# A change to a kernel

A Trainium2 kernel in raw Bass. Each change is traced through the code before it is run; then its result is given, and at the end why.

## The inputs

From the reference program:

~~~python
kernel_name = 'mk_gnn_resnorm_d1_gnn_r8_15c3ff'
~~~

The reference program's inputs, by name, type and shape:

~~~text
x: float32 [1250, 768]
src: int32 [41250]
dst: int32 [41250]
edge_weight1: float32 [41250, 1]
L0_gnn_W_ah: float32 [768, 768]
L0_gnn_b_ah: float32 [768]
L0_gnn_W0: float32 [768, 768]
L0_gnn_a_src0: float32 [4, 192]
L0_gnn_a_dst0: float32 [4, 192]
L0_gnn_b0: float32 [768]
L0_gnn_W1: float32 [768, 768]
L0_gnn_a_src1: float32 [4, 192]
L0_gnn_a_dst1: float32 [4, 192]
L0_gnn_b1: float32 [768]
L0_gnn_W2: float32 [768, 768]
L0_gnn_a_src2: float32 [4, 192]
L0_gnn_a_dst2: float32 [4, 192]
L0_gnn_b2: float32 [768]
L0_gnn_W_out: float32 [2304, 768]
L0_gnn_b_out: float32 [768]
~~~

## The kernel

This version passes the check below. Parts that the changes do not touch are left out, as marked.

~~~python
from contextlib import ExitStack
import concourse.bass as bass
from concourse import mybir
N, D = 1250, 768
LAYERS, HEADS = 3, 4
C = D // HEADS
EDGES = 41250
SLOPE = 0.2
EPS = 1e-05
PT = 125
NT = N // PT
KP = 128
KT = D // KP
LH = LAYERS * HEADS
CK = 3
CHUNKS = EDGES // (PT * CK)
FIELD = 7
DSLOTS = 4
SPARE = 8
AHEAD = CHUNKS + SPARE
BANK = 512
COLS = [(c, min(BANK, N - c)) for c in range(0, N, BANK)]
GROUPS = [(g, min(4, NT - g)) for g in range(0, NT, 4)]
HALF = D // 2
HW = C + 1
PAIRS = LH // 2
HI_FIRST = 3
HEAD_START = 5
FEAT = 6
EARLY = 2
U_AT = 3
PK = 2 * C // KP
OK = LAYERS * KT
PSLOTS = 4
XSLOTS = 2
VSLOTS = 5
NOBODY = -3.0e38
HUGE = 1.0e30
def gnn_program(nc, x, src, dst, W_ah, b_ah, W_all, a_all, b_all, W_out, b_out, out):
    f32, f32r, f16, bf16, i32 = mybir.dt.float32, mybir.dt.float32r, mybir.dt.float16, mybir.dt.bfloat16, mybir.dt.int32
    ALU, ACT, AX = mybir.AluOpType, mybir.ActivationFunctionType, mybir.AxisListType
    ds = bass.ds
    h_dram = nc.dram_tensor("h_dram", (LH, N, C), f32).ap()
    as_dram = nc.dram_tensor("as_dram", (LH, N), f32).ap()
    u_dram = nc.dram_tensor("u_dram", (2 * LH, N), f32).ap()
    xs_dram = nc.dram_tensor("xs_dram", (NT, KP, OK, PT), f32).ap()
    with ExitStack() as ctx:
        def sb(name, shape, dt=f32):
            return ctx.enter_context(nc.sbuf_tensor(name, shape, dt))
        def sem(name):
            return ctx.enter_context(nc.semaphore(name))
        at = {}
        def region(name, words):
            at[name] = -(-nc.sbuf_base // 32) * 32
            return sb(name, [128, words])
        R_CNT = region("R_CNT", NT * N + 4)
        R_CNTT = region("R_CNTT", NT * N + 4)
        R_SMALL = region("R_SMALL", 4072)
        R_HOUT = region("R_HOUT", 2 * D)
        R_X1 = region("R_X1", 7592)
        R_W = region("R_W", OK * D)
        assert at["R_SMALL"] == at["R_CNTT"] + 4 * (NT * N + 4)
        def rounded(name, region, start, shape):
            return nc.alloc_sbuf_tensor_at(name, [128, *shape], f32r, offset=at[region] + 4 * start)
        def view(region, start, rows, shape, dt=f32):
            size = 1
            for s in shape:
                size *= s
            words = size * (2 if dt in (f16, bf16) else 4) // 4
            v = region[0:rows, start:start + words]
            if dt != f32:
                v = v.bitcast(dt)
            names = "abcd"[:len(shape)]
            if len(shape) > 1:
                v = v.rearrange(f"p ({' '.join(names)}) -> p {' '.join(names)}",
                                **dict(zip(names[1:], shape[1:])))
            return v, start + words
# ... lines 78 to 83 left out
        reach, o = view(R_X1, o, CHUNKS, (4, NT))
        blkpos, o = view(R_X1, o, CHUNKS, (2, NT))
        chunkno, o_dist = view(R_X1, o, CHUNKS, (2,))
        x1T, _ = view(R_X1, 0, KP, (KT, N))
        xin, _ = view(R_CNTT, 0, PT, (NT, D))
        Wv, o = view(R_SMALL, 0, KP, (VSLOTS, D))
        Wa, _ = view(R_SMALL, o, KP, (2, C), bf16)
        W_ah_sb, o = view(R_W, 0, KP, (KT, D))
        xT, _ = view(R_W, o, KP, (KT, N))
        W_sb, _ = view(R_W, 0, KP, (LAYERS, KT, D))
        Wo_sb, _ = view(R_W, 0, KP, (OK, D))
        src1h, o = view(R_SMALL, 0, PT, (CK, N), f16)
        dst1h, o = view(R_SMALL, o, PT, (2, CK, 128), f16)
        diag, o = view(R_SMALL, o, PT, (2 * N - PT + 1,), f16)
        nodes, _ = view(R_SMALL, o, PT, (N,), f16)
        dist, _ = view(R_X1, o_dist, PT, (DSLOTS, CK, PT))
        asB, o = view(R_SMALL, 0, PT, (2, N))
        masked, _ = view(R_SMALL, o, PT, (2, N), bf16)
        z, _ = view(R_SMALL, 2 * N, PT, (2, NT, LH))
        uB, o = view(R_CNT, 0, PT, (2, 2, N))
        expo, o = view(R_CNT, o, PT, (XSLOTS, N))
        prob, _ = view(R_CNT, o, PT, (PSLOTS, N))
        hB, _ = view(R_SMALL, 0, PT, (2, NT, HW))
        att, o = view(R_X1, 0, PT, (NT, 2 * C))
        xsT, _ = view(R_X1, o, KP, (PK, N))
        Wo_hi = rounded("Wo_hi", "R_CNTT", 0, (OK, D))
        Wo_lo = rounded("Wo_lo", "R_W", 0, (OK, D))
        xs_first, _ = view(R_CNT, 0, KP, (OK, PT))
        xs_raw = [view(R_CNT, 9508, KP, (OK, PT))[0], view(R_CNT, 2 * N, KP, (OK, PT))[0]]
        xs_hi = [rounded("xs_hi0", "R_X1", 0, (OK, PT)), rounded("xs_hi1", "R_CNT", 5000, (OK, PT))]
        xs_lo = [rounded("xs_lo0", "R_X1", 2256, (OK, PT)), rounded("xs_lo1", "R_CNT", 5000 + 2256, (OK, PT))]
        xres, _ = view(R_HOUT, 0, PT, (2, D))
        yt, o = view(R_SMALL, OK * D - NT * N - 4, PT, (2, D))
        boB, _ = view(R_SMALL, o, PT, (D,))
        yo, _ = view(R_X1, 2 * 2256, PT, (2, D))
        h_outs, _ = view(R_HOUT, 0, 128, (2, D))
        h_out = h_outs[0:PT]
        aB = h_outs
        ident = sb("ident", [128, 128])
        ident16 = diag[:, N - PT:N]
        zero16 = diag[:, 0:PT]
        before = sb("before", [NT, NT])
        u_place = sb("u_place", [128, NT * 2 * LH])
        u = u_place[0:PT].rearrange("p (t h) -> p t h", t=NT)
        V = u_place[:, 0:KT * 2 * LH].rearrange("p (k h) -> p k h", k=KT)
        asad = sb("asad", [PT, NT, 2 * LH])
        s08 = sb("s08", [PT, NT, LH])
        s02 = sb("s02", [PT, NT, LH])
        amax = sb("amax", [PT, NT, LH])
        asadT = h_outs[0:2 * LH].rearrange("p a f -> p (a f)")[:, 0:N]
        b_ah_sb = sb("b_ah_sb", [KP, KT])
        b_all_sb = sb("b_all_sb", [KP, OK])
        b_pair = sb("b_pair", [KP, PK])
        rsum = sb("rsum", [PT, 2, NT])
        rinv = sb("rinv", [PT, 2, NT])
        ab = sb("ab", [NT, 3])
        row = sb("row", [1, 3, NT], i32)
        table = sb("table", [1, NT], i32)
        stats = sb("stats", [PT, 2, 6])
        mv = sb("mv", [PT, 2, 2])
        rstd = sb("rstd", [PT, 2, 2])
        epsc = sb("epsc", [PT, 1])
        uT, _ = view(R_SMALL, 0, 2 * LH, (N,))
        ps = ctx.enter_context(nc.psum_tensor("ps", [128, 8 * BANK], f32))
        bank = lambda b: ps[:, b * BANK:(b + 1) * BANK]
        def out_at(q, t):
            return t * 256 + (3 * BANK if q == 1 and t >= 4 else 0)
        OWN_FIRST = list(range(4, NT)) + list(range(4))
        names = """edges_in x_in wah_in small_in consts_made edges_f edgesT_ps edgesT_sb reach_sb reachT_ps
            ab_sb rows_ps table_sb xT_ps xT_even xT_odd dst_ready dist_done onehot_ready onehot_free acc_ready acc_free
            v_made x1_ps x1_sb asad_ps asadT_ps asadT_sb as_stored
            cntT_ps cntT_sb masked_done max_made mask_ready scores_ready b_pair_sb uT_ps uT_sb u_stored
            w_in h_ps h_sb x_ready exp_done p_ready p_used hB_ones
            rsum_sb rinv_sb out_evac attT_ps attT_sb xs_stored xs_free u_used wo_in
            first_early first_late bo_in wo_hi wo_used wo_lo xs_hi xs_lo res_used y_ps y_sum stat_done std_done yo_ready chain pchain amax_done""".split()
        S = {n: sem(n) for n in names}
        asB_in = [sem("asB_in0"), sem("asB_in1")]
        h_stored = [sem("h_stored0"), sem("h_stored1")]
        uB_in = [sem("uB_in0"), sem("uB_in1")]
        hB_in = [sem("hB_in0"), sem("hB_in1")]
        xs_in = [sem("xs_in0"), sem("xs_in1")]
        res_in = [sem("res_in0"), sem("res_in1")]
        a_in = [sem(f"a_in{l}") for l in range(LAYERS)]
        wv_in = [sem(f"wv_in{i}") for i in range(VSLOTS)]
        out_stored = [sem("out_stored0"), sem("out_stored1")]
        block = ctx.enter_context(nc.Block())
        def chunks_of(eng, b):
            v = eng.value_load(table[0:1, ds(b, 1)], min_val=SPARE << 2 * FIELD,
                               max_val=(AHEAD + CHUNKS * NT + 1 << 2 * FIELD) - 1)
            n = 1 << FIELD
            return eng.snap(v % n), eng.snap(v // n % n), eng.snap(v // (n * n))
        @block.sync
        def _(sp):
            sp.dma_start(e_int[:, 0], dst.rearrange("(c k e) -> c k e", k=CK, e=PT)).then_inc(S["edges_in"], 16)
            sp.dma_start(e_int[:, 1], src.rearrange("(c k e) -> c k e", k=CK, e=PT)).then_inc(S["edges_in"], 16)
            sp.dma_start(xin, x.rearrange("(t p) f -> p t f", p=PT)).then_inc(S["x_in"], 16)
            sp.dma_start(W_ah_sb, W_ah.rearrange("(k p) f -> p k f", p=KP)).then_inc(S["wah_in"], 16)
            sp.dma_start(b_ah_sb[:], b_ah).then_inc(S["small_in"], 16)
            sp.dma_start(b_all_sb[:], b_all).then_inc(S["small_in"], 16)
            sp.wait_ge(S["acc_ready"], NT)
            for l in range(LAYERS):
                if l > 0:
                    sp.wait_ge(S["v_made"], 2 * HEADS * KT * l)
                sp.dma_start(aB.rearrange("p w f -> p (w f)"),
                             a_all[l:l + 1].rearrange("l w f -> l (w f)").broadcast_to((KP, 2 * D))).then_inc(a_in[l], 16)
                for k in range(KT):
# ... lines 190 to 200 left out
                    for hh in range(2):
                        sp.dma_start(asB[:, hh], as_dram[hh:hh + 1].broadcast_to((PT, N))).then_inc(asB_in[hh], 16)
                if l + 1 < LAYERS:
                    sp.wait_ge(S["w_in"], 16 * (l + 1))
            for hh in range(2, LH):
                sp.wait_ge(S["max_made"], NT * (hh - 1))
                sp.dma_start(asB[:, hh % 2], as_dram[hh:hh + 1].broadcast_to((PT, N))).then_inc(asB_in[hh % 2], 16)
            sp.wait_ge(S["uT_sb"], len(GROUPS))
            sp.dma_start(u_dram, uT).then_inc(S["u_stored"], 16)
            sp.wait_ge(S["u_stored"], 16)
            uu = u_dram.rearrange("(w h) n -> h w n", w=2)
            def load_u(p, q):
                sp.dma_start(uB[:, q], uu[ds(2 * p + q, 1)].broadcast_to((PT, 2, N))).then_inc(uB_in[q], 16)
            def load_h(p, q):
                sp.dma_start(hB[:, q, :, 0:C], h_dram[ds(2 * p + q, 1)].rearrange("o (t n) c -> n (o t) c", n=PT)
                             ).then_inc(hB_in[q], 16)
            for q in range(2):
                load_u(0, q)
            sp.wait_ge(h_stored[0], 16 * (NT // 2 + 1))
            sp.wait_ge(h_stored[1], 16 * (NT // 2 + 1))
            sp.wait_ge(S["hB_ones"], 1)
            for q in range(2):
                load_h(0, q)
            sp.wait_ge(h_stored[0], 16 * (LAYERS * NT // 2 + 1))
            sp.wait_ge(h_stored[1], 16 * (LAYERS * NT // 2 + 1))
            with sp.Fori(1, PAIRS) as p:
                for q in range(2):
                    sp.wait_ge(S["u_used"], 2 * p + q - 1)
                    load_u(p, q)
                    sp.wait_ge(S["p_used"], PSLOTS + NT * (2 * p + q - 1))
                    load_h(p, q)
            early = OK - PK
            sp.wait_ge(S["xs_stored"], 16 * PK * (PAIRS - 1))
            sp.wait_ge(S["u_used"], LH - 1)
            sp.dma_start(xs_first[:, 0:early], xs_dram[0, :, 0:early]).then_inc(S["first_early"], 16)
            def load_xs(t):
                if t >= 3:
                    sp.wait_ge(S["xs_hi"], t - 2)
                    sp.wait_ge(S["xs_lo"], t - 2)
                sp.dma_start(xs_raw[t % 2], xs_dram[t]).then_inc(xs_in[t % 2], 16)
            def load_res(t):
                if t >= 2:
                    sp.wait_ge(S["res_used"], t - 1)
                sp.dma_start(xres[:, t % 2], x[t * PT:(t + 1) * PT]).then_inc(res_in[t % 2], 16)
            def store(t):
                sp.wait_ge(S["yo_ready"], t + 1)
                sp.dma_start(out[t * PT:(t + 1) * PT], yo[:, t % 2]).then_inc(out_stored[t % 2], 16)
            for t in range(2):
                load_res(t)
            sp.wait_ge(S["p_used"], PSLOTS + LH * NT)
            sp.dma_start(boB, b_out.broadcast_to((PT, D))).then_inc(S["bo_in"], 16)
            sp.wait_ge(S["xs_stored"], 16 * PK * PAIRS)
            load_xs(1)
            sp.dma_start(xs_first[:, early:OK], xs_dram[0, :, early:OK]).then_inc(S["first_late"], 16)
            load_xs(2)
            for t in range(3, NT):
                load_xs(t)
                load_res(t - 1)
                store(t - 3)
            load_res(NT - 1)
            for t in range(NT - 3, NT):
                store(t)
            sp.wait_ge(out_stored[0], 16 * (NT // 2))
            sp.wait_ge(out_stored[1], 16 * (NT // 2))
        @block.gpsimd
        def _(pool):
            n = [0]
            def link(ins):
                n[0] += 1
                ins.then_inc(S["pchain"], 1)
                pool.wait_ge(S["pchain"], n[0])
            link(nc.gpsimd.memset(ident[:], 0.0))
            link(nc.gpsimd.affine_select(out=ident[:], in_=ident[:], compare_op=ALU.not_equal, fill=1.0,
                                         base=0, pattern=[[-1, 128]], channel_multiplier=1))
            link(nc.gpsimd.memset(before[:], 1.0))
            link(nc.gpsimd.affine_select(out=before[:], in_=before[:], compare_op=ALU.is_gt, fill=0.0,
                                         base=0, pattern=[[1, NT]], channel_multiplier=-1))
            link(nc.gpsimd.memset(diag, 0.0))
            link(nc.gpsimd.tensor_copy(ident16, ident[0:PT, 0:PT]))
            link(nc.gpsimd.iota(nodes, pattern=[[1, N]], base=0, channel_multiplier=0,
                                allow_small_or_imprecise_dtypes=True))
            link(nc.gpsimd.iota(blkpos[:, 0], pattern=[[PT, NT]], base=0, channel_multiplier=0,
                                allow_small_or_imprecise_dtypes=True))
            link(nc.gpsimd.iota(blkpos[:, 1], pattern=[[PT, NT]], base=PT - 1, channel_multiplier=0,
                                allow_small_or_imprecise_dtypes=True))
# ... lines 286 to 290 left out
            nc.gpsimd.memset(hB[:, :, :, C:HW], 1.0).then_inc(S["hB_ones"], 1)
            pool.wait_ge(S["p_used"], PSLOTS + NT)
            pool.dma_start(Wo_sb, W_out.rearrange("(k p) f -> p k f", p=KP)).then_inc(S["wo_in"], 16)
            pool.sem_inc(S["xs_free"], 1)
            with pool.Fori(0, PAIRS) as p:
                for k in range(PK):
                    pool.wait_ge(S["attT_sb"], 9 * p + 3 * k + 4)
                    pool.dma_start(xs_dram.rearrange("t p k n -> p k t n")[:, ds(PK * p + k, 1)],
                                   xsT[:, k].rearrange("p (o t n) -> p o t n", o=1, n=PT)).then_inc(S["xs_stored"], 16)
                pool.wait_ge(S["xs_stored"], 16 * PK * (p + 1))
                pool.sem_inc(S["xs_free"], 1)
        @block.scalar
        def _(act):
# ... lines 304 to 306 left out
            def distances(b, c, g):
                act.wait_ge(S["dst_ready"], g + 1)
                act.wait_ge(S["edgesT_sb"], 2)
                for k in range(CK):
                    nc.scalar.activation(dist[:, ds(g % DSLOTS, 1), k], nodes[:, ds(b * PT, PT)].rearrange("p (o n) -> p o n", o=1),
                                         ACT.Abs, bias=edgeT[:, 0, k, ds(c, 1)], scale=-1.0).then_inc(S["dist_done"], 1)
# ... lines 313 to 325 left out
            def counts_out(b2, half):
                act.wait_ge(S["acc_ready"], 2 * b2 + half + 1)
                nc.scalar.copy(cnt[:, ds(2 * b2 + half, 1)],
                               ps[0:PT, half * 3 * BANK:half * 3 * BANK + N].rearrange("p (o n) -> p o n", o=1)
                               ).then_inc(S["acc_free"], 1)
            act.sem_inc(S["dist_done"], CK * AHEAD)
# ... lines 332 to 339 left out
            for i in range(0, KT * len(GROUPS), 2):
                k, (g, w) = i // len(GROUPS), GROUPS[i % len(GROUPS)]
                act.wait_ge(S["xT_ps"], i + 1)
                nc.scalar.copy(xT[:, k, g * PT:(g + w) * PT], bank(4 + i % 4)[:, 0:w * PT]).then_inc(S["xT_even"], 1)
            act.wait_ge(S["small_in"], 32)
            for step in range(KT * KT):
                if step < NT * len(GROUPS):
                    j, (g, w) = step // len(GROUPS), GROUPS[step % len(GROUPS)]
                    act.wait_ge(S["cntT_ps"], step + 1)
                    nc.scalar.copy(cntT[:, j, g * PT:(g + w) * PT], bank(6 + step % 2)[0:PT, 0:w * PT]
                                   ).then_inc(S["cntT_sb"], 1)
                if step % KT == KT - 1:
                    m = step // KT
                    act.wait_ge(S["x1_ps"], m + 1)
                    o = (m % 2) * 3 * BANK
                    nc.scalar.activation(x1T[:, m], ps[:, o:o + N], ACT.Relu, bias=b_ah_sb[:, m:m + 1]
                                         ).then_inc(S["x1_sb"], 1)
            act.wait_ge(S["v_made"], 2 * HEADS * KT * LAYERS)
            act.wait_ge(S["asadT_ps"], 1)
            nc.scalar.copy(asadT, ps[0:2 * LH, 0:N]).then_inc(S["asadT_sb"], 1)
            act.wait_ge(S["as_stored"], 16)
            act.wait_ge(S["asad_ps"], 1)
            act.sem_inc(h_stored[0], 16)
            act.sem_inc(h_stored[1], 16)
            def h_tile(l, t):
                act.wait_ge(S["h_ps"], NT * l + t + 1)
                act.wait_ge(h_stored[t % 2], 16 * (NT // 2 * l + t // 2 + 1))
                nc.scalar.copy(h_out[:, t % 2].rearrange("p (c f) -> p c f", c=2),
                               ps[0:PT, (t % 2) * 2 * BANK:(t % 2 + 1) * 2 * BANK]
                               .rearrange("p (c f) -> p c f", c=2)[:, :, 0:HALF]).then_inc(S["h_sb"], 1)
                act.wait_ge(S["h_sb"], NT * l + t + 3)
                act.dma_start(h_dram.rearrange("(l h) n c -> n l h c", l=LAYERS)[t * PT:(t + 1) * PT, ds(l, 1)],
                              h_out[:, t % 2].rearrange("p (o h c) -> p o h c", o=1, h=HEADS)
                              ).then_inc(h_stored[t % 2], 16)
            def exp_tile(p, r):
                p, r = p + r // (2 * NT), r % (2 * NT)
                n = 2 * NT * p + r
                act.wait_ge(S["x_ready"], n + 1)
                act.wait_ge(S["p_used"], n + 1)
                act.wait_ge(S["scores_ready"], 1)
                nc.scalar.activation(prob[:, r % PSLOTS], expo[:, r % XSLOTS], ACT.Exp,
                                     bias=s02[:, r % NT, ds(2 * p + r // NT, 1)]).then_inc(S["exp_done"], 1)
            act.sem_inc(S["exp_done"], XSLOTS)
            act.sem_inc(S["out_evac"], NT + 1)
            act.sem_inc(S["attT_sb"], 1)
            with act.Fori(0, LAYERS - 1) as l:
                for t in range(NT):
                    h_tile(l, t)
            for t in range(NT):
                h_tile(LAYERS - 1, t)
                if t >= NT - PSLOTS // 2:
                    exp_tile(0, 2 * (t - (NT - PSLOTS // 2)))
                    exp_tile(0, 2 * (t - (NT - PSLOTS // 2)) + 1)
                if t == U_AT:
                    for i, (g, w) in enumerate(GROUPS):
                        act.wait_ge(S["uT_ps"], i + 1)
                        nc.scalar.copy(uT[:, g * PT:(g + w) * PT], bank(5 + i)[0:2 * LH, 0:w * PT]
                                       ).then_inc(S["uT_sb"], 1)
            def head_out(p, q):
                act.wait_ge(S["rinv_sb"], 2 * p + q + 1)
                if q == 0:
                    act.wait_ge(S["attT_ps"], 9 * p + 1)
                for t in range(NT):
                    o = out_at(q, t)
                    nc.scalar.activation(att[:, t, q * C:(q + 1) * C], ps[0:PT, o:o + C], ACT.Copy,
                                         scale=rinv[:, q, t:t + 1]).then_inc(S["out_evac"], 1)
            def features(p, k):
                if k == 0:
                    act.wait_ge(S["xs_free"], p + 1)
                    nc.scalar.copy(b_pair[:], b_all_sb[:, ds(PK * p, PK)]).then_inc(S["b_pair_sb"], 1)
                    act.wait_ge(S["b_pair_sb"], p + 1)
                for i, (g, w) in enumerate(GROUPS):
                    act.wait_ge(S["attT_ps"], 9 * p + 3 * k + i + 2)
                    nc.scalar.activation(xsT[:, k, g * PT:(g + w) * PT], bank(5 + i)[:, 0:w * PT], ACT.Relu,
                                         bias=b_pair[:, k:k + 1]).then_inc(S["attT_sb"], 1)
            def pair(p, last):
                for r in range(NT, 2 * NT if last else 3 * NT):
                    exp_tile(p, r)
                    if r == NT + EARLY:
                        head_out(p, 0)
                    if r == 2 * NT + EARLY:
                        head_out(p, 1)
                    if not last and r >= 3 * NT - PK:
                        features(p, r - (3 * NT - PK))
                if last:
                    act.wait_ge(S["p_ready"], LH * NT)
                    act.wait_ge(S["wo_in"], 16)
                    for k in range(HI_FIRST):
                        round_wo(k)
                    head_out(p, 1)
                    for k in range(PK):
                        features(p, k)
            def round_wo(k):
                nc.scalar.copy(Wo_hi[:, k], Wo_sb[:, k]).then_inc(S["wo_hi"], 1)
            for r in range(PSLOTS, NT):
                exp_tile(0, r)
            with act.Fori(0, PAIRS - 1) as p:
                pair(p, False)
            pair(PAIRS - 1, True)
            for k in range(HI_FIRST, OK):
                round_wo(k)
            for t in range(NT):
                if t + 1 < NT:
                    if t >= 2:
                        act.wait_ge(S["y_ps"], t)
                    act.wait_ge(xs_in[(t + 1) % 2], 16 * (t // 2 + 1))
                    nc.scalar.copy(xs_hi[(t + 1) % 2][:], xs_raw[(t + 1) % 2]).then_inc(S["xs_hi"], 1)
                act.wait_ge(S["stat_done"], t + 1)
                nc.scalar.activation(rstd[:, t % 2, 0:1], mv[:, t % 2, 1:2], ACT.Sqrt, bias=epsc[:, 0:1]).then_inc(S["std_done"], 1)
        @block.vector
        def _(dve):
            n = [0]
            def link(ins):
                n[0] += 1
                ins.then_inc(S["chain"], 1)
                dve.wait_ge(S["chain"], n[0])
            nc.vector.memset(epsc[:], EPS)
            dve.wait_ge(S["edges_in"], 32)
            link(nc.vector.tensor_copy(e_f[:, 0], e_int[:, 0]))
            nc.vector.tensor_copy(e_f[:, 1], e_int[:, 1]).then_inc(S["edges_f"], 1)
            link(nc.vector.tensor_reduce(span[:, 0:1], e_f[:, 0], axis=AX.XY, op=ALU.min))
            link(nc.vector.tensor_reduce(span[:, 1:2], e_f[:, 0], axis=AX.XY, op=ALU.max))
            dve.wait_ge(S["consts_made"], 1)
            link(nc.vector.tensor_scalar(reach[:, 0], blkpos[:, 1], span[:, 0:1], None, ALU.is_ge))
            link(nc.vector.tensor_scalar(reach[:, 1], blkpos[:, 0], span[:, 1:2], None, ALU.is_le))
            link(nc.vector.tensor_tensor(reach[:, 0], reach[:, 0], reach[:, 1], ALU.mult))
            link(nc.vector.tensor_scalar(reach[:, 2], reach[:, 0], chunkno[:, 0:1], None, ALU.mult))
            nc.vector.tensor_scalar(reach[:, 3], reach[:, 0], chunkno[:, 1:2], None, ALU.mult).then_inc(S["reach_sb"], 1)
            nc.vector.memset(edgeT[:, 0, :, CHUNKS:CHUNKS + 2], -1.0)
            for which in range(2):
                dve.wait_ge(S["edgesT_ps"], which + 1)
                nc.vector.tensor_copy(edgeT[:, which, :, 0:CHUNKS], bank(which)[0:PT, 0:CK * CHUNKS]
                                      .rearrange("p (k c) -> p k c", k=CK)).then_inc(S["edgesT_sb"], 1)
            dve.wait_ge(S["reachT_ps"], 1)
            link(nc.vector.tensor_reduce(ab[:, 0:2], bank(2)[0:NT, 0:256].rearrange("p (w c) -> p w c", w=2)[:, :, 0:CHUNKS],
                                         axis=AX.X, op=ALU.max))
            link(nc.vector.tensor_scalar(ab[:, 0:1], ab[:, 0:1], 1.0, None, ALU.max))
# ... lines 477 to 541 left out
            link(nc.vector.tensor_scalar(z[:, 1], ad, SLOPE, None, ALU.mult))
            link(nc.vector.tensor_tensor(u[:, :, 0:LH], ad, z[:, 0], ALU.subtract))
            link(nc.vector.tensor_tensor(u[:, :, LH:2 * LH], z[:, 1], z[:, 0], ALU.subtract))
            dve.sem_inc(S["amax_done"], 1)
            def exponent_tile(p, r):
                p, r = p + r // (2 * NT), r % (2 * NT)
# ... lines 548 to 555 left out
                if r % NT == NT - 1:
                    dve.wait_ge(S["x_ready"], n + 1)
                    dve.sem_inc(S["u_used"], 1)
            def weight_tile(p, r):
                p, r = p + r // (2 * NT), r % (2 * NT)
                dve.wait_ge(S["exp_done"], 2 * NT * p + r + XSLOTS + 1)
                nc.vector.scalar_tensor_tensor(out=prob[:, r % PSLOTS], in0=prob[:, r % PSLOTS], scalar=HUGE,
                                               in1=cntT[:, r % NT], op0=ALU.min, op1=ALU.mult
                                               ).then_inc(S["p_ready"], 1)
            def invert(p, q):
                dve.wait_ge(S["p_used"], 2 * NT * p + NT * (q + 1) + PSLOTS)
                dve.wait_ge(S["out_evac"], NT * (2 * p + q + 1) + 1)
                for t0, t1 in ((0, 4), (4, NT)):
                    o = out_at(q, t0)
                    ins = nc.vector.tensor_scalar(rsum[:, q, t0:t1], ps[0:PT, o:o + (t1 - t0) * 256]
                                                  .rearrange("p (t w) -> p t w", w=256)[:, :, C], 1e-16, None, ALU.add)
                ins.then_inc(S["rsum_sb"], 1)
                dve.wait_ge(S["rsum_sb"], 2 * p + q + 1)
                nc.vector.reciprocal(rinv[:, q], rsum[:, q]).then_inc(S["rinv_sb"], 1)
            def pair(p, last):
                for r in range(EARLY + 1, (2 * NT if last else 2 * NT + EARLY + 1)):
                    if not (last and r + XSLOTS >= 2 * NT):
                        exponent_tile(p, r + XSLOTS)
                    weight_tile(p, r)
                    if r == NT + EARLY:
                        invert(p, 0)
                invert(p, 1)
            for r in range(XSLOTS):
                exponent_tile(0, r)
            for r in range(EARLY + 1):
                exponent_tile(0, r + XSLOTS)
                weight_tile(0, r)
            with dve.Fori(0, PAIRS - 1) as p:
                pair(p, False)
            pair(PAIRS - 1, True)
            def rest_wo(k):
                dve.wait_ge(S["wo_hi"], k + 1)
                dve.wait_ge(S["wo_used"], k + 1)
                nc.vector.tensor_tensor(Wo_lo[:, k], Wo_sb[:, k], Wo_hi[:, k].bitcast(f32), ALU.subtract
                                        ).then_inc(S["wo_lo"], 1)
            def rest_xs(t):
                dve.wait_ge(S["xs_hi"], t)
                nc.vector.tensor_tensor(xs_lo[t % 2][:], xs_raw[t % 2], xs_hi[t % 2][:].bitcast(f32), ALU.subtract
                                        ).then_inc(S["xs_lo"], 1)
            for k in range(OK - PK):
                rest_wo(k)
            rest_xs(1)
            for k in range(OK - PK, OK):
                rest_wo(k)
            dve.wait_ge(S["bo_in"], 16)
            for t in range(NT):
                i = t % 2
                if 2 <= t + 1 < NT:
                    rest_xs(t + 1)
                dve.wait_ge(S["y_ps"], t + 1)
                y_ps = ps[0:PT, (1 - i) * 2 * BANK:(2 - i) * 2 * BANK].rearrange("p (c f) -> p c f", c=2)[:, :, 0:HALF]
                ins = nc.vector.tensor_tensor(yt[:, i].rearrange("p (c f) -> p c f", c=2), y_ps,
                                              boB.rearrange("p (c f) -> p c f", c=2), ALU.add)
                ins.then_inc(S["y_sum"], 1)
                dve.wait_ge(S["y_sum"], t + 1)
                dve.wait_ge(res_in[i], 16 * (t // 2 + 1))
                nc.vector.scalar_tensor_tensor(out=yt[:, i], in0=yt[:, i], scalar=0.0, in1=xres[:, i],
                                               op0=ALU.max, op1=ALU.add).then_inc(S["res_used"], 1)
                dve.wait_ge(S["res_used"], t + 1)
                for c in range(2):
                    ins = nc.vector.bn_stats(stats[:, c], yt[:, i, c * HALF:(c + 1) * HALF])
                link(ins)
                nc.vector.bn_aggr(mv[:, i], stats[:].rearrange("p c s -> p (c s)")).then_inc(S["stat_done"], 1)
                dve.wait_ge(S["std_done"], t + 1)
                link(nc.vector.reciprocal(rstd[:, i, 1:2], rstd[:, i, 0:1]))
                if t >= 2:
                    dve.wait_ge(out_stored[i], 16 * (t // 2))
                nc.vector.tensor_scalar(yo[:, i], yt[:, i], mv[:, i, 0:1], rstd[:, i, 1:2], ALU.subtract,
                                        ALU.mult).then_inc(S["yo_ready"], 1)
        @block.tensor
        def _(pe):
            mm = nc.tensor.matmul
            pe.wait_ge(S["consts_made"], 1)
            pe.wait_ge(S["edges_f"], 1)
            for which in range(2):
                for k in range(CK):
                    ins = nc.tensor.transpose(bank(which)[0:PT, k * CHUNKS:(k + 1) * CHUNKS], e_f[:, which, k],
# ... lines 638 to 644 left out
            pe.wait_ge(S["ab_sb"], 1)
            mm(bank(3)[0:1, 0:NT], ab[:, 0:1], ident[0:NT, 0:NT], start=True, stop=True)
            mm(bank(3)[0:1, NT:2 * NT], ab[:, 1:2], ident[0:NT, 0:NT], start=True, stop=True)
            mm(bank(3)[0:1, 2 * NT:3 * NT], ab[:, 2:3], before[:], start=True, stop=False)
            mm(bank(3)[0:1, 2 * NT:3 * NT], ab[:, 0:1], ident[0:NT, 0:NT], start=False, stop=True).then_inc(S["rows_ps"], 1)
            pe.wait_ge(S["table_sb"], 1)
            pe.wait_ge(S["edgesT_sb"], 2)
            pe.sem_inc(S["onehot_free"], CK * AHEAD + CK)
            pe.sem_inc(S["acc_free"], 2)
            with pe.Fori(0, NT // 2) as b2:
                for half in range(2):
                    b = 2 * b2 + half
                    acc = ps[0:PT, half * 3 * BANK:half * 3 * BANK + N]
                    first, end, ahead = chunks_of(pe, b)
                    pe.wait_ge(S["acc_free"], b + 1)
                    for o, w in COLS:
                        mm(acc[:, o:o + w], ident16, diag[:, ds((N - PT) - b * PT + o, w)], start=True, stop=False,
                           skip_group_check=True)
                    with pe.Fori(first, end) as c:
                        g = ahead + c
                        pe.wait_ge(S["dst_ready"], g + 1 + DSLOTS)
                        for k in range(CK):
                            pe.wait_ge(S["onehot_ready"], CK * g + k + 1)
                            for o, w in COLS:
                                ins = mm(acc[:, o:o + w],
                                         dst1h[:, ds(g % 2, 1), k, 0:PT].rearrange("p o n -> p (o n)"),
                                         src1h[:, k, o:o + w], start=False, stop=False, skip_group_check=True)
                            ins.then_inc(S["onehot_free"], 1)
                    for o, w in COLS:
                        ins = mm(acc[:, o:o + 2], zero16, diag[:, 0:2], start=False, stop=True,
                                 skip_group_check=True)
                    ins.then_inc(S["acc_ready"], 1)
            pe.wait_ge(S["x_in"], 16)
            pe.wait_ge(S["acc_free"], 2 + NT)
            for i in range(KT * len(GROUPS)):
                k, (g, w) = i // len(GROUPS), GROUPS[i % len(GROUPS)]
                if i >= 4:
                    pe.wait_ge(S["xT_odd" if i % 2 else "xT_even"], (i - 4) // 2 + 1)
                for t in range(w):
                    ins = nc.tensor.transpose(bank(4 + i % 4)[:, t * PT:(t + 1) * PT],
# ... lines 685 to 689 left out
            for m in range(KT):
                if m >= 2:
                    pe.wait_ge(S["x1_sb"], m - 1)
                for k in range(KT):
                    for o, w in COLS:
                        oo = (m % 2) * 3 * BANK + o
                        ins = mm(ps[:, oo:oo + w], W_ah_sb[:, k, m * KP:(m + 1) * KP], xT[:, k, o:o + w],
                                 start=(k == 0), stop=(k == KT - 1))
                    if k == KT - 1:
# ... lines 699 to 710 left out
            for k in range(KT):
                for o, w in COLS:
                    ins = mm(ps[0:2 * LH, o:o + w], V[:, k], x1T[:, k, o:o + w], start=(k == 0), stop=(k == KT - 1))
            ins.then_inc(S["asadT_ps"], 1)
            pe.wait_ge(S["cntT_sb"], NT * len(GROUPS))
# ... lines 716 to 720 left out
            pe.sem_inc(S["h_sb"], 2)
            pe.sem_inc(S["p_used"], PSLOTS)
            def h_layer(l, last):
                pe.wait_ge(S["w_in"], 16 * (l + 1))
                for t in range(NT):
                    pe.wait_ge(S["h_sb"], NT * l + t + 1)
                    for k in range(KT):
                        for c in range(2):
                            o = (t % 2 * 2 + c) * BANK
                            ins = mm(ps[0:PT, o:o + HALF].rearrange("p (o f) -> p o f", o=1), x1T[:, k, t * PT:(t + 1) * PT],
                                     W_sb[:, ds(l, 1), k, c * HALF:(c + 1) * HALF],
                                     start=(k == 0), stop=(k == KT - 1))
                    ins.then_inc(S["h_ps"], 1)
                    if last and t == U_AT:
                        pe.wait_ge(S["amax_done"], 1)
                        for i, (g, w) in enumerate(GROUPS):
                            for tt in range(w):
# ... lines 738 to 746 left out
            def tile(p, r):
# ... lines 748 to 752 left out
                for t in OWN_FIRST:
                    if j == 0 and t == 4:
                        pe.wait_ge(S["out_evac"], NT * (2 * p + q) + 1)
                        if q == 1:
                            pe.wait_ge(S["attT_sb"], 9 * p + 1)
                    if j == 0 and t in (0, 2):
                        pe.wait_ge(S["out_evac"], NT * (2 * p + q) + t + 3)
                    o = out_at(q, t)
                    ins = mm(ps[0:PT, o:o + HW], prob[:, r % PSLOTS, t * PT:(t + 1) * PT], hB[:, q, j],
                             start=(j == 0 and t % 2 == 0), stop=(j == NT - 1), skip_group_check=True)
                ins.then_inc(S["p_used"], 1)
            def features(p, k):
                if k == 0:
                    pe.wait_ge(S["out_evac"], NT * (2 * p + 3) + 1)
                for i, (g, w) in enumerate(GROUPS):
                    if k > 0:
                        pe.wait_ge(S["attT_sb"], 9 * p + 3 * (k - 1) + i + 2)
                    else:
                        pe.wait_ge(S["attT_sb"], 9 * p + 1)
                    for t in range(w):
                        ins = nc.tensor.transpose(bank(5 + i)[:, t * PT:(t + 1) * PT],
                                                  att[:, g + t, k * KP:(k + 1) * KP], ident[0:PT, 0:PT])
                    ins.then_inc(S["attT_ps"], 1)
            def pair(p, last):
                for r in range(FEAT, 2 * NT if last else 2 * NT + FEAT):
                    tile(p, r)
                    if r >= 2 * NT + FEAT - PK:
                        features(p, r - (2 * NT + FEAT - PK))
            for r in range(FEAT):
                tile(0, r)
            with pe.Fori(0, PAIRS - 1) as p:
                pair(p, False)
            pair(PAIRS - 1, True)
            pe.wait_ge(S["wo_in"], 16)
            pe.wait_ge(S["first_early"], 16)
            pe.wait_ge(S["out_evac"], NT * LH + 1)
            for k in range(OK):
                if k == HEAD_START:
                    for kk in range(PK):
                        features(PAIRS - 1, kk)
                if k == OK - PK:
                    pe.wait_ge(S["first_late"], 16)
                for c in range(2):
                    o = (2 + c) * BANK
                    ins = mm(ps[0:PT, o:o + HALF], xs_first[:, k], Wo_sb[:, k, c * HALF:(c + 1) * HALF],
                             start=(k == 0), stop=(k == OK - 1))
                ins.then_inc(S["wo_used"], 1)
            pe.wait_ge(S["wo_used"], OK)
            pe.sem_inc(S["y_ps"], 1)
            for t in range(1, NT):
                i = t % 2
                pe.wait_ge(S["xs_hi"], t)
                pe.wait_ge(S["xs_lo"], t)
                if t >= 2:
                    pe.wait_ge(S["y_sum"], t - 1)
                for k in range(OK):
                    if t == 1:
                        pe.wait_ge(S["wo_lo"], k + 1)
                    for c in range(2):
                        o = ((1 - i) * 2 + c) * BANK
                        half = slice(c * HALF, (c + 1) * HALF)
                        for n, (xx, ww) in enumerate(((xs_hi, Wo_hi), (xs_hi, Wo_lo), (xs_lo, Wo_hi))):
                            ins = mm(ps[0:PT, o:o + HALF], xx[i][:, k], ww[:, k, half],
                                     start=(k == 0 and n == 0), stop=(k == OK - 1 and n == 2))
                ins.then_inc(S["y_ps"], 1)
_OUT = (N, D)
def kernel(**inputs):
    import numpy as np
    import concourse.bacc as bacc
    from concourse.bass_utils import run_bass_kernel_spmd
    i = {k: np.asarray(v) for k, v in inputs.items()}
    p = "L0_gnn_"
    arrays = {
        "x": i["x"], "src": i["src"], "dst": i["dst"],
        "W_ah": i[p + "W_ah"],
        "b_ah": i[p + "b_ah"].reshape(KT, KP).T,
        "W_all": np.stack([i[f"{p}W{l}"] for l in range(LAYERS)]),
        "a_all": np.stack([np.stack([i[f"{p}a_src{l}"].reshape(D), i[f"{p}a_dst{l}"].reshape(D)])
                           for l in range(LAYERS)]),
        "b_all": np.stack([i[f"{p}b{l}"] for l in range(LAYERS)]).reshape(OK, KP).T,
        "W_out": i[p + "W_out"],
        "b_out": i[p + "b_out"].reshape(1, D),
    }
    arrays = {f"in_{k}": np.ascontiguousarray(v) for k, v in arrays.items()}
    nc = bacc.Bacc("TRN2", target_bir_lowering=False, num_devices=1)
    args = [nc.dram_tensor(k, v.shape, mybir.dt.from_np(v.dtype), kind="ExternalInput").ap()
            for k, v in arrays.items()]
    args.append(nc.dram_tensor("out_0", _OUT, mybir.dt.float32, kind="ExternalOutput").ap())
    gnn_program(nc, *args)
    r = run_bass_kernel_spmd(nc, [arrays], core_ids=[0])
    return r.results[0]["out_0"]
~~~

## The check

Each version is built for the chip and then run in the instruction-level simulator with its race detector on. The run must end, and the outputs must be finite and agree with the reference within bounds. A version can fail by a data race, a semaphore race, a deadlock, NaN or inf, wrong values, a read of memory that it has not written, or a refusal by the build. The simulator fills memory that was never written with NaN and refuses most reads of bytes that still belong to an earlier tile.

## Change 1, to the kernel above

~~~diff
--- before.py
+++ after.py
@@ -25,7 +25,7 @@
 HW = C + 1
 PAIRS = LH // 2
 HI_FIRST = 3
-HEAD_START = 5
+HEAD_START = 3
 FEAT = 6
 EARLY = 2
 U_AT = 3
@@ -112,6 +112,7 @@
         xs_raw = [view(R_CNT, 9508, KP, (OK, PT))[0], view(R_CNT, 2 * N, KP, (OK, PT))[0]]
         xs_hi = [rounded("xs_hi0", "R_X1", 0, (OK, PT)), rounded("xs_hi1", "R_CNT", 5000, (OK, PT))]
         xs_lo = [rounded("xs_lo0", "R_X1", 2256, (OK, PT)), rounded("xs_lo1", "R_CNT", 5000 + 2256, (OK, PT))]
+        early = OK - PK
         xres, _ = view(R_HOUT, 0, PT, (2, D))
         yt, o = view(R_SMALL, OK * D - NT * N - 4, PT, (2, D))
         boB, _ = view(R_SMALL, o, PT, (D,))
@@ -155,7 +156,7 @@
             cntT_ps cntT_sb masked_done max_made mask_ready scores_ready b_pair_sb uT_ps uT_sb u_stored
             w_in h_ps h_sb x_ready exp_done p_ready p_used hB_ones
             rsum_sb rinv_sb out_evac attT_ps attT_sb xs_stored xs_free u_used wo_in
-            first_early first_late bo_in wo_hi wo_used wo_lo xs_hi xs_lo res_used y_ps y_sum stat_done std_done yo_ready chain pchain amax_done""".split()
+            first_in late_hi late_lo bo_in wo_hi wo_used wo_lo xs_hi xs_lo res_used y_ps y_sum stat_done std_done yo_ready chain pchain amax_done""".split()
         S = {n: sem(n) for n in names}
         asB_in = [sem("asB_in0"), sem("asB_in1")]
         h_stored = [sem("h_stored0"), sem("h_stored1")]
@@ -229,10 +230,11 @@
                     load_u(p, q)
                     sp.wait_ge(S["p_used"], PSLOTS + NT * (2 * p + q - 1))
                     load_h(p, q)
-            early = OK - PK
             sp.wait_ge(S["xs_stored"], 16 * PK * (PAIRS - 1))
             sp.wait_ge(S["u_used"], LH - 1)
-            sp.dma_start(xs_first[:, 0:early], xs_dram[0, :, 0:early]).then_inc(S["first_early"], 16)
+            sp.dma_start(xs_first[:, 0:early], xs_dram[0, :, 0:early]).then_inc(S["first_in"], 16)
+            sp.wait_ge(S["u_used"], LH)
+            sp.dma_start(xs_raw[1][:, 0:early], xs_dram[1, :, 0:early]).then_inc(xs_in[1], 16)
             def load_xs(t):
                 if t >= 3:
                     sp.wait_ge(S["xs_hi"], t - 2)
@@ -250,8 +252,6 @@
             sp.wait_ge(S["p_used"], PSLOTS + LH * NT)
             sp.dma_start(boB, b_out.broadcast_to((PT, D))).then_inc(S["bo_in"], 16)
             sp.wait_ge(S["xs_stored"], 16 * PK * PAIRS)
-            load_xs(1)
-            sp.dma_start(xs_first[:, early:OK], xs_dram[0, :, early:OK]).then_inc(S["first_late"], 16)
             load_xs(2)
             for t in range(3, NT):
                 load_xs(t)
@@ -436,13 +436,19 @@
             with act.Fori(0, PAIRS - 1) as p:
                 pair(p, False)
             pair(PAIRS - 1, True)
+            act.wait_ge(xs_in[1], 16)
+            act.wait_ge(S["p_used"], PSLOTS + LH * NT)
+            nc.scalar.copy(xs_hi[1][:, 0:early], xs_raw[1][:, 0:early]).then_inc(S["xs_hi"], 1)
+            act.wait_ge(S["attT_sb"], 9 * PAIRS + 1)
+            nc.scalar.copy(xs_hi[1][:, early:OK], xsT[:, :, PT:2 * PT]).then_inc(S["late_hi"], 1)
             for k in range(HI_FIRST, OK):
                 round_wo(k)
             for t in range(NT):
-                if t + 1 < NT:
-                    if t >= 2:
-                        act.wait_ge(S["y_ps"], t)
-                    act.wait_ge(xs_in[(t + 1) % 2], 16 * (t // 2 + 1))
+                if 2 <= t + 1 < NT:
+                    act.wait_ge(S["y_ps"], t)
+                    if t == 1:
+                        act.wait_ge(S["late_lo"], 1)
+                    act.wait_ge(xs_in[(t + 1) % 2], 16 * ((t + 2) // 2 if t % 2 == 0 else (t + 1) // 2))
                     nc.scalar.copy(xs_hi[(t + 1) % 2][:], xs_raw[(t + 1) % 2]).then_inc(S["xs_hi"], 1)
                 act.wait_ge(S["stat_done"], t + 1)
                 nc.scalar.activation(rstd[:, t % 2, 0:1], mv[:, t % 2, 1:2], ACT.Sqrt, bias=epsc[:, 0:1]).then_inc(S["std_done"], 1)
@@ -597,10 +603,15 @@
                 dve.wait_ge(S["xs_hi"], t)
                 nc.vector.tensor_tensor(xs_lo[t % 2][:], xs_raw[t % 2], xs_hi[t % 2][:].bitcast(f32), ALU.subtract
                                         ).then_inc(S["xs_lo"], 1)
-            for k in range(OK - PK):
+            for k in range(HEAD_START):
                 rest_wo(k)
-            rest_xs(1)
-            for k in range(OK - PK, OK):
+            dve.wait_ge(S["xs_hi"], 1)
+            nc.vector.tensor_tensor(xs_lo[1][:, 0:early], xs_raw[1][:, 0:early], xs_hi[1][:, 0:early].bitcast(f32),
+                                    ALU.subtract).then_inc(S["xs_lo"], 1)
+            dve.wait_ge(S["late_hi"], 1)
+            nc.vector.tensor_tensor(xs_lo[1][:, early:OK], xsT[:, :, PT:2 * PT], xs_hi[1][:, early:OK].bitcast(f32),
+                                    ALU.subtract).then_inc(S["late_lo"], 1)
+            for k in range(HEAD_START, OK):
                 rest_wo(k)
             dve.wait_ge(S["bo_in"], 16)
             for t in range(NT):
@@ -784,17 +795,17 @@
                 pair(p, False)
             pair(PAIRS - 1, True)
             pe.wait_ge(S["wo_in"], 16)
-            pe.wait_ge(S["first_early"], 16)
+            pe.wait_ge(S["first_in"], 16)
             pe.wait_ge(S["out_evac"], NT * LH + 1)
             for k in range(OK):
                 if k == HEAD_START:
                     for kk in range(PK):
                         features(PAIRS - 1, kk)
-                if k == OK - PK:
-                    pe.wait_ge(S["first_late"], 16)
+                if k == early:
+                    pe.wait_ge(S["attT_sb"], 9 * PAIRS + 1)
                 for c in range(2):
                     o = (2 + c) * BANK
-                    ins = mm(ps[0:PT, o:o + HALF], xs_first[:, k], Wo_sb[:, k, c * HALF:(c + 1) * HALF],
+                    ins = mm(ps[0:PT, o:o + HALF], xs_first[:, k] if k < early else xsT[:, k - early, 0:PT], Wo_sb[:, k, c * HALF:(c + 1) * HALF],
                              start=(k == 0), stop=(k == OK - 1))
                 ins.then_inc(S["wo_used"], 1)
             pe.wait_ge(S["wo_used"], OK)
@@ -808,6 +819,9 @@
                 for k in range(OK):
                     if t == 1:
                         pe.wait_ge(S["wo_lo"], k + 1)
+                        if k == early:
+                            pe.wait_ge(S["late_hi"], 1)
+                            pe.wait_ge(S["late_lo"], 1)
                     for c in range(2):
                         o = ((1 - i) * 2 + c) * BANK
                         half = slice(c * HALF, (c + 1) * HALF)
~~~

### Trace

1. Hunks in diff order.
 - `HEAD_START` goes from 5 to 3: the last pair's `features` start on PE at k=3.
 - `early = OK - PK` moves to the outer scope; OK=18, PK=3, early=15.
 - Semaphores: `first_early` and `first_late` go; `first_in`, `late_hi` and `late_lo` come.
 - sync: `xs_first` early load renamed; a new partial load of `xs_raw[1]` follows `u_used >= LH`.
 - sync: `load_xs(1)` and the late load of `xs_first`, both after `xs_stored`, are removed.
 - scalar: `xs_hi[1]` is made in two pieces, the second from `xsT`; loop guards and `xs_in` counts change.
 - vector: `xs_lo[1]` is made in two pieces, between `rest_wo` 0..2 and 3..17.
 - tensor: k>=15 of tile 0 reads `xsT[:, k - early, 0:PT]` behind `attT_sb`; tile 1 waits for `late_hi` and `late_lo` at k=15.

2. Addresses, in words. R_CNT: `uB` 0..5000 (slot 1 is 2500..5000), `expo` 5000..7500, `prob` 7500..12500, `xs_raw[1]` 2500..4750, `xs_hi[1]` 5000..7250, `xs_lo[1]` 7256..9506. R_X1: `att` 0..3840 and `xsT` 3840..7590, with k=0 at 3840, k=1 at 5090, k=2 at 6340. Also in R_X1: `xs_hi[0]` 0..2250, `xs_lo[0]` 2256..4506, and `yo` at 2*2256=4512, slot 0 at 4512..5280, slot 1 at 5280..6048.

3. Does the early load of `xs_raw[1]` overwrite a live `uB[:, 1]`? The last head raises `u_used` to 12 after `x_ready`, and the load waits for LH=12. Its source, k=0..14 of `xs_dram[1]`, comes from pairs 0..4, and `xs_stored` at 16*PK*5 is waited first. Lines of `exponent_tile` are left out; the printed `x_ready` wait precedes the count. Closed.

4. Is `xs_in` counted right? `xs_in[1]` gets 16 from the new load, 32 from t=3 and 48 from t=5. Scalar at t=1 wants tile 2: `xs_in[0]` at 16*(2//2)=16. At t=2, tile 3: 16*(4//2)=32. At t=4, tile 5: 16*3=48. At t=8, tile 9: 80, the fifth load. `xs_hi` reaches 1 from the early copy and 2 at t=1, so `load_xs(3)` waiting for `xs_hi` and `xs_lo` at 1 still guards `xs_raw[1]`, which the late pieces do not read. The counts agree.

5. Do the new writes hit `expo` or `prob`? Scalar waits for `p_used` at PSLOTS+120, which follows every weight tile and every exp. DVE writes `xs_lo[1]` only after `xs_hi` 1, behind that same wait. Closed.

6. Are the late operands right? `features` writes `xsT[:, k, g*PT:...]` with the feature on the partition and the node in the column. The DMA view `"p (o t n)"` sends columns 125..250 to `xs_dram[1]`, so the slice `PT:2 * PT` is tile 1 and `0:PT` is tile 0. Shapes are 128x3x125 on both sides. `attT_sb` starts at 1 and gains 9 per pair: 55 = 9*6+1 is its final value. Both readers wait for 55; DVE gets it through `late_hi`. PE's new stationary operand is fp32 SBUF with an fp32 moving operand, as for `xs_first`. Legal.

7. Can the order lock? Scalar rounds k=0..2, then needs `attT_ps`; PE gives it at k=3 after three `wo_used`. DVE runs `rest_wo` 0..2 (wo_hi 3, wo_used 3 reachable), then waits `xs_hi` 1 and `late_hi`, which scalar posts before `round_wo(3)`. PE at k=15 waits only for 55. PE t=1 then waits for `xs_lo` 1 and `wo_lo` in turn. Scalar at t=1 waits for `late_lo`, posted before `rest_wo(3)`. No cycle. PSUM: `out_evac` 121 frees the q=0 accumulator; the q=1 head uses columns 0..1024 and 2560 up, so banks 2 and 3 stay clear of it, and the transposes use banks 5..7 after `out_evac` 131. No conflict.

8. The removed block carried an ordering as well as data. What did `load_xs(1)` after `sp.wait_ge(S["xs_stored"], 16 * PK * PAIRS)` protect? Pool issues the last pair's stores, reading all 1250 columns of `xsT[:, k]`: words 3840..5090 for k=0 and 5090..6340 for k=1. DVE later writes `yo[:, 0]` at 4512..5280, over the end of k=0 and the start of k=1. Formerly DVE's `rest_xs(1)` waited for `xs_hi` 1, scalar for `xs_in[1]` 16, and that load sat behind `xs_stored` 288. So `yo[:, 0]` was ordered after the stores.

9. Does anything in the new version replace it for t=0? DVE's waits up to the write, one by one:
 - `xs_hi` 1 comes from the early load, behind `xs_stored` 240 only, which covers pairs 0..4.
 - `late_hi` comes from `attT_sb` 55, which lets pool issue its DMA but says nothing of its completion.
 - `wo_hi` comes from scalar, whose only link to pool is `wo_in` and `xs_free` at 6, reached after pair 4's stores.
 - `wo_used` and `y_ps` 1 come from PE, which now waits for `first_in` and `attT_sb`; `first_late`, which sat behind 288, is gone.
 - `bo_in` is issued on sync before the 288 wait; `res_in[0]` for tile 0 earlier still.
 - `std_done` 1 is posted by scalar at t=0, before its `xs_in[0]` wait at t=1.
 - `out_stored` is waited only from t=2.
 No wait reaches `xs_stored` 288. The Trainium skill's DMA page says a DMA's data movement is known finished only by its full completion count, so the write of `yo[:, 0]` and the store's read of `xsT` for k=0 and k=1 are unordered.

10. Is t=1 also open? `yo[:, 1]` and `xs_lo[0]` follow `rest_xs(2)`, which waits for `xs_hi` 2, scalar's `xs_in[0]` 16, and `load_xs(2)`, behind 288. `late_lo` gates scalar there too. `xs_hi[0]` covers only `att`, whose transposes are done. Only `yo[:, 0]` is exposed.

11. Does the late scalar read of `xsT` (k=1, 5215..5340) meet `yo[:, 0]`? DVE waited for `late_hi`, and PE's tile-0 read precedes `y_ps` 1. Those are ordered; only the store DMA is not.

12. Weighing: counts, operands, slots and progress hold. The one fault is the missing happens-before between pool's last stores from `xsT` and DVE's first `yo` write over the same words. In time the stores will probably finish long before, so values should stay right, but nothing in the program orders the two, and a race detector that works on ordering should report it. The forecast is a data race in SBUF at `yo[:, 0]`.

Verdict before the run: it fails with a data race (chance of passing: 12 in 100).

### Result

The version failed with a data race.

~~~text
RaceCondition: Single-core race (core 0)
WRITE(R_X1) without proper synchronization with prior op READ(R_X1) that updates xs_stored to 256, but this WRITE only waited on xs_stored >= 240. The prior op is SDMA packets on SWDGE queue 0 (qPoolDynamic) engines 0,1,2,3,4,5,6,7,8,9,10,11,12,13,14,15 (#16 on engine 0).
Prior Instruction I-305 :  PL DMACopy out=[dt.float32@xs_dram_set:R[Pool_tmp_303][[2250, 128], [288000, 10], [1, 125]], R64[Pool_bcreg1_lo:Pool_bcreg1_hi]] in=[dt.float32@R_X1_set+3840:[[7592, 128], [125, 10], [1, 125]], R64[Pool_bcreg1_lo:Pool_bcreg1_hi]] queue=qPoolDynamic mode=Copy oob_is_err=True cce_op=AluOpType.bypass single_packet=False ant_dge_precooked=False  update:S[xs_stored]+=16
Current Instruction I-3057 : DVE TensorScalarPtr wait:S[chain]>=27 out=[dt.float32@R_X1_set+4512:[[7592, 125], [1, 768]]] in=[dt.float32@R_SMALL_set+1320:[[4072, 125], [1, 768]], dt.float32@mv_set:[[4, 125], [1, 1]], dt.float32@rstd_set+1:[[4, 125], [1, 1]]] op0=AluOpType.subtract reverse0=False op1=AluOpType.mult reverse1=False apply_transpose=False is_tensor_scalar_addr=False is_scalar_tensor_tensor=False is_tensor_tensor_scan=False negate_second_output=False  update:S[yo_ready]++1
~~~

## Trying a fix

Step 9 found this fault: the message's DVE write at R_X1+4512, 768 words wide, is `yo[:, 0]`; the Pool read at +3840, raising `xs_stored` to 256, is the last pair's k=0 store, while DVE inherits only 240. A repair must put 288 before that write, covering k=1 too.

~~~diff
--- before.py
+++ after.py
@@ -637,4 +637,6 @@
                 if t >= 2:
                     dve.wait_ge(out_stored[i], 16 * (t // 2))
+                if t == 0:
+                    dve.wait_ge(S["xs_stored"], 16 * PK * PAIRS)
                 nc.vector.tensor_scalar(yo[:, i], yt[:, i], mv[:, i, 0:1], rstd[:, i, 1:2], ALU.subtract,
                                         ALU.mult).then_inc(S["yo_ready"], 1)
~~~

288 is the final total of `xs_stored`, so the wait means that all eighteen stores have finished before `yo[:, 0]`, and no later increment can disturb it. Pool's stores need only `attT_sb` up to 55, posted before scalar's tile loop, so no cycle forms. `xs_lo[0]` and `yo[:, 1]` already sit behind `load_xs(2)`. The remaining risk is a second race in the split tile-1 operands that this report hid; the counts recheck cleanly. Chance of passing: 90 in 100.

The patched version passed the check.

The run confirms that DVE's wait for 288 cures the fault and that no second race showed; the patched version was not run on a chip. The wait also covers the k=2 store (6340 up), which `yo[:, 0]` does not overlap, but one shared count cannot single out two stores in flight. DVE gives up running tile 0's output write beside those stores.

## Why change 1 failed

The deciding rule is the Trainium skill's, in its DMA page: only the full semaphore count shows that a DMA has finished. Before the change, `load_xs(1)` behind sync's wait for 288 gave DVE that order through `rest_xs(1)`, and the load behind `first_late` gave it again through PE. A chip could store overwritten features for later tiles; how often is not run.

The trace in hindsight. Steps 8 and 9 decided it, and both hold. The message names only the k=0 store; the overlap of `yo[:, 0]` with k=1 (5090..5280) is unordered in the same way by the addresses of step 2, and the wait for 288 covers it too. Those words are columns 0..190, which lie in tiles 0 and 1, and their late features are no longer read from `xs_dram`; the values at risk are those of k=0 in columns 672..1250, tiles 5 to 9. Step 3 leaned partly on `exponent_tile`, of which lines 548 to 555 are left out, and step 12's timing remark is a guess, not run. The patched version, which adds only one wait, agrees with the closed doubts on counts, operands and progress in the simulator.

To carry over. When a change drops a DMA load whose issue waited for earlier stores, list every later write into those stores' source buffer, aliases such as `yo` over `xsT` included, and find another wait that reaches the stores' full count.
